# A change to a kernel

A Trainium2 kernel in raw Bass. Each change is traced through the code before it is run; then its result is given, and at the end why.

## The inputs

From the reference program:

~~~python
kernel_name = 'mk_adaln_d2_jaxref_r8_f7acf5'
~~~

The reference program's inputs, by name, type and shape:

~~~text
L0_attn_x: float32 [2, 1024, 256]
L0_attn_Wq: float32 [256, 256]
L0_attn_bq: float32 [256]
L0_attn_Wk: float32 [256, 256]
L0_attn_bk: float32 [256]
L0_attn_Wv: float32 [256, 256]
L0_attn_bv: float32 [256]
L0_ffn_gate_w: float32 [64, 256]
L0_ffn_gu_w: float32 [64, 128, 256]
L0_ffn_dp_w: float32 [64, 256, 64]
L0_ffn_sh_gate_w: float32 [64, 256]
L0_ffn_sh_up_w: float32 [64, 256]
L0_ffn_sh_down_w: float32 [256, 64]
L0_ffn_sh_gate1_w: float32 [1, 256]
L0_c: float32 [2, 256]
L0_wmod: float32 [256, 1536]
L1_attn_W_query: float32 [256, 256]
L1_attn_W_key: float32 [256, 256]
L1_attn_W_value: float32 [256, 256]
L1_attn_W_out: float32 [256, 256]
L1_attn_b_out: float32 [256]
L1_ffn_W_q: float32 [256, 128]
L1_ffn_keys: float32 [2, 64, 64]
L1_ffn_down_embed: float32 [512, 256]
L1_ffn_up_embed: float32 [512, 256]
L1_ffn_gate_w: float32 [256, 1024]
L1_ffn_up_w: float32 [256, 1024]
L1_ffn_down_w: float32 [1024, 256]
L1_c: float32 [2, 256]
L1_wmod: float32 [256, 1536]
~~~

## The kernel

This version passes the check below. Parts that the changes do not touch are left out, as marked.

~~~python
from contextlib import ExitStack
import concourse.bass as bass
from concourse import mybir
F32 = mybir.dt.float32
F32R = mybir.dt.float32r
BF16 = mybir.dt.bfloat16
U32 = mybir.dt.uint32
ALU = mybir.AluOpType
ACT = mybir.ActivationFunctionType
AX = mybir.AxisListType
P = 128
BATCH, SEQ, D = 2, 1024, 256
T = BATCH * SEQ
NT = T // P
TB = SEQ // P
KC = D // P
GW = 512
NG = T // GW
GB = SEQ // GW
EPS = 1e-5
E0, I0, TOPK = 64, 64, 8
PAIRS0 = E0 // 2 + 1
HEADS, HD = 16, 16
# ... lines 24 to 27 left out
SA, CA_, GA, SB_, CB, GB_ = range(6)
# ... lines 29 to 31 left out
C_ID, C_MS, C_MT, C_BLK, C_IOTA, C_RANK, C_SEL, C_SELR = 0, 128, 256, 384, 392, 456, 464, 976
C_N = 1104
def bc(ap, axis, n):
    v = ap.unsqueeze(axis)
    shape = list(v.shape)
    shape[axis] = n
    return v.to_broadcast(shape)
class Tick:
    def __init__(self, sem):
        self.sem, self.n = sem, 0
# ... lines 42 to 47 left out
def build(nc, a):
    ctx = ExitStack()
    held = []
    def sem(name):
        held.append(nc.alloc_semaphore(name=name))
        return held[-1]
# ... lines 54 to 57 left out
    def sb(stack, name, shape, dt=F32):
        return stack.enter_context(nc.sbuf_tensor(name, shape, dt))
    with ctx:
        wt_dram = nc.dram_tensor("router_weights_t", (2 * PAIRS0, T), F32, kind="Internal").ap()
        qk_dram = nc.dram_tensor("qk_parts", (2, 3, BATCH * D, SEQ), BF16, kind="Internal").ap()
        ctx_dram = nc.dram_tensor("context_t", (BATCH * HEADS * CXR, SEQ), F32, kind="Internal").ap()
        rz_dram = nc.dram_tensor("inverse_sums", (BATCH * HEADS, SEQ), F32, kind="Internal").ap()
        ps = ctx.enter_context(nc.psum_tensor("ps", [P, 8, GW], F32))
        consts = sb(ctx, "consts", [P, C_N])
# ... lines 67 to 70 left out
        h_lo = sb(ctx, "h_lo", [P, KC, T], F32R)
# ... lines 72 to 79 left out
        modc = sb(ctx, "modc", [P, 2, 12, BATCH])
        gtmp = sb(ctx, "gtmp", [P, 2, 2, 2, KC, BATCH])
# ... lines 82 to 89 left out
        def ln_pool(pool, ln, groups=range(NG)):
            for g in groups:
                pool.wait_ge(s_var, ln * NG + g + 1)
                nc.gpsimd.tensor_tensor(rstd[:, 4 * g:4 * g + 4], veps[:, 4 * g:4 * g + 4], half[:, 4 * g:4 * g + 4],
                                        ALU.pow).then_inc(s_rstd, 1)
        def ln_stats(g, link):
            for t in range(4 * g, 4 * g + 4):
                last = nc.vector.bn_stats(stats[:, t, :], x_tok[:, t, :])
            link(last)
            for t in range(4 * g, 4 * g + 4):
                last = nc.vector.bn_aggr(mv[:, t, :], stats[:, t, :])
            link(last)
            nc.vector.tensor_scalar(veps[:, 4 * g:4 * g + 4], mv[:, 4 * g:4 * g + 4, 1], EPS, None,
                                    ALU.add).then_inc(s_var, 1)
        def ln_rows(dve, g, ready, ln):
            dve.wait_ge(s_rstd, ln * NG + g + 1)
            for t in range(4 * g, 4 * g + 4):
                last = nc.vector.tensor_scalar(xn[:, t, :], x_tok[:, t, :], mv[:, t, 0:1], rstd[:, t:t + 1],
                                               ALU.subtract, ALU.mult)
            last.then_inc(ready, 1)
        def ln_transposes(g, bank):
            for c in range(KC):
                for j in range(4):
                    last = nc.tensor.transpose(ps[:, bank + c, j * P:(j + 1) * P],
                                               xn[:, 4 * g + j, c * P:(c + 1) * P], ident)
            return last
# ... lines 116 to 127 left out
        def low_h(pool, g, s_split):
            cols = slice(g * GW, (g + 1) * GW)
            pool.wait_ge(s_split, g + 1)
            return nc.gpsimd.tensor_tensor(h_lo[:, :, cols], h_t[:, :, cols], h_hi[:, :, cols].bitcast(F32),
                                           ALU.subtract)
        def chain(name, engine):
            tick = Tick(sem(name))
            def link(ins):
# ... lines 136 to 143 stand in the diff
            return last
        def guard(g, tmp, link):
            link(nc.vector.tensor_scalar(tmp[0], g, 0.0, 2.0, ALU.is_ge, ALU.mult))
# ... lines 147 to 161 stand in the diff
            wqkv = sb(st, "wqkv", [P, 3, KC, D])
            wq_hi = sb(st, "wqkv_hi", [P, 3, KC, D], F32R)
# ... lines 164 to 166 left out
            wmod = sb(st, "wmod", [P, KC, 6 * D])
# ... lines 168 to 174 left out
            probs_t = sb(st, "probs_t", [P, 2, SEQ])
            mx = sb(st, "mx", [P, NT])
            nmx = sb(st, "nmx", [P, NT])
            zs = sb(st, "zs", [P, NT])
# ... lines 179 to 186 stand in the diff
                 "a_wmod1")]
            s_proj, s_pev_a, s_pev_d, s_cb = [sem(n) for n in ("a_proj", "a_pev_act", "a_pev_dve", "a_cb")]
# ... lines 189 to 209 stand in the diff
                    nc.scalar.activation(csilu[:, :, :, :], cond[:, :, :, :], ACT.Silu).then_inc(s_csilu, 1)
                    act.wait_ge(s_wqkv, 48)
# ... lines 212 to 221 stand in the diff
                                                 bias=bqk[:, 0, m:m + 1]).then_inc(s_pev_a, 1)
                @block.vector
                def _(dve):
# ... lines 225 to 229 left out
                    dve.wait_ge(s_const, 16)
                    nc.vector.tensor_copy(cbf[:, :], consts[:, 0:384]).then_inc(s_cb, 1)
                    dve.wait_ge(s_x[0], 16)
                    ln_stats(0, link)
                    dve.wait_ge(s_x[1], 16)
                    ln_stats(1, link)
                    ln_rows(dve, 0, s_ln, 0)
# ... lines 237 to 243 stand in the diff
                            dve.wait_ge(s_x[g + 2], 16)
                            ln_stats(g + 2, link)
                        if g + 1 < NG:
                            ln_rows(dve, g + 1, s_ln, 0)
                        for m in range(KC):
                            dve.wait_ge(s_proj, 6 * g + 2 + m + 1)
                            nc.vector.tensor_scalar(kt[:, m, g * GW:(g + 1) * GW], ps[:, 4 + m, :],
                                                    bqk[:, 1, m:m + 1], None, ALU.add).then_inc(s_pev_d, 1)
                        for m in range(2):
                            dve.wait_ge(s_proj, 6 * g + 4 + m + 1)
# ... lines 254 to 259 stand in the diff
                    pool.wait_ge(s_half, 1)
                    ln_pool(pool, 0, range(2))
# ... lines 262 to 264 left out
                    for g in range(NG):
                        if g + 2 < NG:
                            ln_pool(pool, 0, (g + 2,))
                        low_h(pool, g, s_h).then_inc(s_hlo, 1)
# ... lines 269 to 276 stand in the diff
                            last = nc.tensor.matmul(ps[:, 1, b * D:(b + 1) * D], crep[:, b, k, :],
                                                    wmod[:, k, GA * D:(GA + 1) * D], start=k == 0, stop=k == KC - 1)
                    last.then_inc(s_modp, 1)
                    pe.wait_ge(s_modd, 1)
                    pe.wait_ge(s_const, 16)
                    pe.wait_ge(s_wqkv, 48)
                    pe.wait_ge(s_wlo, 1)
                    pe.wait_ge(s_ln, 1)
                    ln_transposes(0, 0).then_inc(s_lnt, 1)
                    for g in range(NG):
                        pe.wait_ge(s_h, g + 1)
                        for w in range(2):
                            for m in range(KC):
# ... lines 290 to 292 left out
                                for n, wt in enumerate((wq_hi, wq_lo)):
                                    for k in range(KC):
# ... lines 295 to 300 stand in the diff
                                for k in range(KC):
                                    last = nc.tensor.matmul(ps[:, 2 + 2 * w + m, :], wq_hi[:, w, k, m * P:(m + 1) * P],
# ... lines 303 to 311 stand in the diff
                            for i in range(2):
                                t = 4 * g + 2 * m + i
                                for n, (h, wt) in enumerate(((h_hi, wq_hi), (h_hi, wq_lo), (h_lo, wq_hi))):
                                    for k in range(KC):
                                        last = nc.tensor.matmul(ps[:, 6 + m, i * D:(i + 1) * D],
# ... lines 317 to 322 stand in the diff
            s_mod1 = sem("b_mod1")
            with nc.Block() as block:
                @block.sync
                def _(sp):
                    sp.dma_start(wmod[:, :, :], a["wmod1"].rearrange("(k p) n -> p k n", p=P)).then_inc(s_wmod1, 16)
                @block.tensor
                def _(pe):
                    def scores(t):
                        b, i = divmod(t, TB)
                        n = (i + 1) * P
                        if t >= 2:
                            pe.wait_ge(s_exp, t - 1)
# ... lines 335 to 358 left out
                    def values(t):
# ... lines 360 to 368 left out
                        last.then_inc(s_av, 1)
                    scores(0)
                    for t in range(NT):
                        if t + 1 < NT:
                            scores(t + 1)
                        if t:
# ... lines 375 to 381 stand in the diff
                @block.scalar
                def _(act):
                    for t in range(NT + 1):
                        if t < NT:
                            n = (t % TB + 1) * P
                            act.wait_ge(s_mx, t + 1)
                            if t >= 3:
                                act.wait_ge(s_pt, pt_count(t - 2) - 1)
                            nc.scalar.activation(probs[:, t % 3, 0:n],
                                                 ps[:, 2 * (t % 2):2 * (t % 2) + 2, :].rearrange("p a n -> p (a n)")[:, 0:n],
                                                 ACT.Exp, bias=nmx[:, t:t + 1], scale=D ** -0.5,
                                                 accum_out=zs[:, t:t + 1]).then_inc(s_exp, 1)
                        u = t - 1
                        if u in hi_blocks:
                            act.wait_ge(s_pt, pt_count(u) + 1)
                            if u >= 2:
                                act.wait_ge(s_av, u - 1)
# ... lines 399 to 401 left out
                def _(dve):
                    link = chain("b_dve", dve)
                    def output(u):
# ... lines 405 to 408 left out
                        nc.vector.tensor_tensor(x_tok[:, u, :], x_tok[:, u, :], att2[:, u % 2, :],
                                                ALU.add).then_inc(s_out, 1)
                    for t in range(NT + 1):
                        if t < NT:
# ... lines 413 to 417 left out
                            nc.vector.tensor_scalar(nmx[:, t:t + 1], mx[:, t:t + 1], -(D ** -0.5), None,
                                                    ALU.mult).then_inc(s_mx, 1)
                        if t >= 2:
                            output(t - 2)
                        if t >= 1:
# ... lines 423 to 425 left out
                            if u >= 2:
                                dve.wait_ge(s_av, u - 1)
# ... lines 428 to 436 stand in the diff
            E2 = E0 + 2
            gw = sb(st, "gate_w_t", [P, KC, E2])
            lg = sb(st, "logits", [P, NT, E2])
            lrep = sb(st, "lrep", [P, NT, E0])
            top = sb(st, "top", [P, NT, TOPK])
            ex = sb(st, "ex", [P, NT, E0])
            sel = sb(st, "sel", [P, NT, E0])
# ... lines 444 to 450 stand in the diff
            with nc.Block() as block:
                @block.sync
                def _(sp):
                    sp.dma_start(gw[:, :, :], a["gate0"].rearrange("(k p) e -> p k e", p=P)).then_inc(s_gw, 16)
                    for n, w in enumerate(("wq1", "wk1", "wv1")):
                        sp.dma_start(wqkv1[:, n], a[w].rearrange("(k p) n -> p k n", p=P)).then_inc(s_w1, 16)
# ... lines 457 to 463 stand in the diff
                        act.wait_ge(s_wtp, g + 1)
                        nc.scalar.copy(wt[:, g * GW:(g + 1) * GW], ps[0:E2, 6 + g % 2, :]).then_inc(s_wte, 1)
                    def exponentials(g):
                        act.wait_ge(s_exi, g + 1)
# ... lines 468 to 477 stand in the diff
                            .then_inc(s_lgc, 1)
# ... lines 479 to 489 left out
                def _(dve):
# ... lines 491 to 503 left out
                    def weigh(g):
# ... lines 505 to 511 left out
                        nc.vector.tensor_tensor(wts[:, ts, 0:E0], ex[:, ts, :], bc(zsum[:, ts], 2, E0),
                                                ALU.mult).then_inc(s_w, 1)
                    link(nc.vector.memset(wts[:, :, E0 + 1:E0 + 2], 0.0))
# ... lines 515 to 535 stand in the diff
                                            ALU.subtract)
                @block.tensor
                def _(pe):
# ... lines 539 to 547 left out
                    pe.wait_ge(s_ln, 1)
                    ln_transposes(0, 0).then_inc(s_lnt, 1)
                    for g in range(NG):
                        if g + 1 < NG:
                            pe.wait_ge(s_ln, g + 2)
# ... lines 553 to 569 left out
        def ffn(tag, layer, pairs, w_ap, weighted, side=None):
            with ExitStack() as st:
# ... lines 572 to 599 left out
                with nc.Block() as block:
                    @block.sync
                    def _(sp):
                        def load(b, q, slot):
                            fixed = isinstance(q, int)
                            first, rows_at = (q * P, q * 2) if fixed else (sp.snap(q * P), sp.snap(q * 2))
                            if not fixed or b or q >= 3:
                                sp.wait_ge(s_wlo, pairs_before(b, q) if fixed and q < 3 else
# ... lines 608 to 613 stand in the diff
                                        used = b * units
                                    sp.wait_ge(s_int, used)
                                rows = wt_dram[bass.ds(rows_at, 2), b * SEQ:(b + 1) * SEQ]
                                sp.dma_start(wbc[:, slot, :], bc(rows, 1, P // 2)).then_inc(wb_in[slot], 16)
# ... lines 618 to 626 left out
                    def _(pe):
                        def gate_up(b, u, s):
                            slot, g = s // 2, s % 2
                            cols = slice(b * SEQ + g * GW, b * SEQ + (g + 1) * GW)
# ... lines 631 to 642 left out
                        def down(b, u, s):
                            slot, g = s // 2, s % 2
                            fixed = isinstance(u, int)
# ... lines 646 to 688 left out
                    def _(act):
# ... lines 690 to 699 left out
                        def step(b, u, s):
                            if s % 2 == 0:
                                slot = (s // 2 + 1) % 3
# ... lines 703 to 813 left out
                                straight(b, u)
# ... lines 815 to 821 stand in the diff
        bo = sb(ctx, "bo", [P, KC])
        s_wo, s_z0, s_rz0, s_rst0, s_c0, s_rzb0 = [sem(f"f_{n}") for n in ("wo", "z0", "rz0", "rst0", "ctx0", "rzb0")]
        def load_sums(sp, b, ready):
            rows = ctx_dram.rearrange("(u r) n -> u r n", r=CXR)[b * HEADS:(b + 1) * HEADS, HD, :]
            sp.dma_start(z128[:, b, :], rows.rearrange("u (a n) -> u a n", a=P // HEADS)).then_inc(ready, 16)
        def load_context(sp, b, high, low, ready):
            rows = ctx_dram.rearrange("(u r) n -> u r n", r=CXR)
            for k in range(KC):
                u = b * HEADS + k * P // HD
                for dst, r in ((high, 0), (low, 32)):
                    sp.dma_start(dst[:, k, :], rows[u:u + P // HD, r:r + HD, :]).then_inc(ready, 16)
# ... lines 833 to 835 left out
        def spread_inverse(sp, b, dst, ready):
            for k in range(KC):
                u = b * HEADS + k * P // HD
                sp.dma_start(dst[:, k, :], bc(rz_dram[u:u + P // HD, :], 1, HD)).then_inc(ready, 16)
# ... lines 840 to 854 stand in the diff
            with nc.Block() as block:
                @block.sync
                def _(sp):
# ... lines 858 to 869 stand in the diff
                        act.wait_ge(s_lnt, g + 1)
                        ln_modulate(1, SA, CA_, g, 0)
                        high_h(1, SA, CA_, g, 0).then_inc(s_h, 1)
                    def second(j):
                        act.wait_ge(s_rest, j + 1)
# ... lines 875 to 880 stand in the diff
                                act.wait_ge(s_sts[j % 4], 48 * (j // 4))
                            nc.scalar.copy(part1[:, j % 4, :], ps[:, 2 + j % 4, :]).then_inc(s_p1, 1)
# ... lines 883 to 890 stand in the diff
                @block.vector
                def _(dve):
                    link = chain("e_dve", dve)
# ... lines 894 to 904 stand in the diff
                                dve.wait_ge(s_p3, j - 3)
                            nc.vector.tensor_tensor(rest[:, j % 4, :], ps[:, 2 + j % 4, :], part1[:, j % 4, :],
                                                    ALU.subtract).then_inc(s_rest, 1)
                        for t in range(4 * g, 4 * g + 4):
                            dve.wait_ge(s_vhi, t - t % 2 + 2)
                            last = nc.vector.tensor_tensor(v_tile(t)[:, :, 32:CXR], v_bank(t),
                                                           v_tile(t)[:, :, 0:HD].bitcast(F32), ALU.subtract)
                            if t % 2:
                                last.then_inc(s_v, 1)
# ... lines 914 to 932 stand in the diff
                    ln_transposes(0, 0).then_inc(s_lnt, 1)
                    for g in range(NG):
                        pe.wait_ge(s_h, g + 1)
                        for w in range(2):
                            for m in range(KC):
                                if g:
                                    pe.wait_ge(s_p1, 4 * (g - 1) + 2 * w + m + 1)
                                    pe.wait_ge(s_rest, 4 * (g - 1) + 2 * w + m + 1)
                                for n, wt in enumerate((wq_hi, wq_lo)):
                                    for k in range(KC):
# ... lines 943 to 948 stand in the diff
                                for k in range(KC):
                                    last = nc.tensor.matmul(ps[:, 2 + 2 * w + m, :], wq_hi[:, w, k, m * P:(m + 1) * P],
# ... lines 951 to 959 stand in the diff
                            for i in range(2):
                                t = 4 * g + 2 * m + i
                                for n, (h, wt) in enumerate(((h_hi, wq_hi), (h_hi, wq_lo), (h_lo, wq_hi))):
                                    for k in range(KC):
                                        last = nc.tensor.matmul(ps[:, 6 + m, i * D:(i + 1) * D],
                                                                h[:, k, t * P:(t + 1) * P], wt[:, 2, k, :],
                                                                start=n == 0 and k == 0, stop=n == 2 and k == KC - 1)
# ... lines 967 to 973 stand in the diff
            NTI = len(tiles)
# ... lines 975 to 977 left out
                     [(2, n - (NTI - EARLY))] if n >= NTI - EARLY else [] for n in range(NTI)]
# ... lines 979 to 998 stand in the diff
            def hi_count(u, n):
                own = [m for m in range(NTI) if (m in HI_DVE) == (n in HI_DVE)]
                return (s_hid if n in HI_DVE else s_hia), u * len(own) + (own.index(n) + 1)
# ... lines 1002 to 1007 left out
            def before(u, n, back):
                if n >= back:
                    return u, n - back
                return None if isinstance(u, int) and u == 0 else (u + (-1), n - back + NTI)
            with nc.Block() as block:
# ... lines 1013 to 1034 stand in the diff
                            load(it * 4 + (4 + s), s, it * (4 * NTI) + NTI * (1 + s))
                            store(it * 4 + (1 + s), (1 + s) % 2, it * 8 + 2 * (2 + s))
# ... lines 1037 to 1042 left out
                    for u in range(NU - 3, NU):
                        store(u, u % 2, 2 * u + 2)
                        if u == NU - 2:
                            sp.wait_ge(s_rz0, 1)
                            store_inverse(sp, 0, s_rst0)
                            sp.wait_ge(s_rst0, 16)
# ... lines 1049 to 1057 stand in the diff
                                continue
                            pool.wait_ge(*hi_count(u, n))
                            w = width(n)
                            nc.gpsimd.tensor_tensor(p_lo[:, n % RING, 0:w], ptile[:, n % RING, 0:w],
                                                    p_hi[:, n % RING, 0:w].bitcast(F32), ALU.subtract).then_inc(s_lop, 1)
# ... lines 1063 to 1068 left out
                def _(pe):
                    def s_item(w, u, sl, i):
                        half = (w * (TB + 1) + i) % 2
                        start = isinstance(u, int) and u == 0
                        if i < TB:
                            if i == 0:
                                pe.wait_ge(qk_in[sl], (u - sl) * (96 // 4) + 96)
# ... lines 1076 to 1112 left out
                    def av_tile(u, par, n):
                        g, j = tiles[n]
                        off = (max(4 * g, j) - 4 * g) * P
                        if n == 0:
                            pe.wait_ge(s_v, u + 1)
                        if j == 0 and not (isinstance(u, int) and u == 0):
                            pe.wait_ge(s_cx, u * 2 + (g - 1))
# ... lines 1120 to 1123 left out
                        last.then_inc(s_av, 1)
                    def unit(u, s):
                        for n in range(NTI):
                            st_tile(u, s % NS, n)
                            for v, i in ITEMS[n]:
                                if not isinstance(u, int) or u + v < NU:
                                    s_item((s + v) % 4, u + v, (s + v) % NS, i)
# ... lines 1131 to 1137 stand in the diff
                        s_item(1, 1, 1, i)
                    unit(0, 0)
# ... lines 1140 to 1147 left out
                def _(act):
                    def context(u, par, g):
                        act.wait_ge(s_av, u * NTI + (4 if g == 0 else NTI))
                        if g == 0 and not (isinstance(u, int) and u < 2):
                            act.wait_ge(s_cst[par], (u - par) * 8)
                        nc.scalar.copy(cx[:, par, g * GW:(g + 1) * GW], ps[0:CXR, 6 + g, :]).then_inc(s_cx, 1)
# ... lines 1154 to 1168 left out
                    def unit(u, s):
                        for n in range(NTI):
# ... lines 1171 to 1175 left out
                            nc.scalar.activation(ptile[:, n % RING, 0:w], ps[:, 4 + n % 2, 0:w], ACT.Exp,
                                                 scale=HD ** -0.5).then_inc(s_exp, 1)
# ... lines 1178 to 1192 left out
                    unit(NU - 1, 1)
                    high(NU - 1, NTI - 1)
# ... lines 1195 to 1201 stand in the diff
                        half = (w * (TB + 1) + i) % 2
                        k = (i + 1) * P
                        dve.wait_ge(s_si, u * (TB + 1) + (i + 1))
                        nc.vector.reduce_max(hmax[:, w % 2, i:i + 1],
                                             ps[:, 2 * half:2 * half + 2, :].rearrange("p a n -> p (a n)")[:, 0:k],
                                             AX.X).then_inc(s_mx, 1)
                    def link(ins, u, k):
                        ins.then_inc(s_dch, 1)
                        dve.wait_ge(s_dch, u * 3 + (1 + k + 1))
                    def minus_max(w, u):
                        m = hmax[:, w % 2, :]
                        parts = [mparts[:, KR + n * TB:KR + (n + 1) * TB] for n in range(3)]
                        dve.wait_ge(s_mx, u * TB + TB)
                        if not (isinstance(u, int) and u == 0):
                            dve.wait_ge(s_row, u)
# ... lines 1217 to 1275 left out
        with ExitStack() as keep:
# ... lines 1277 to 1280 left out
            with ExitStack() as mid:
                rt = sb(mid, "rt", [P, NT, 2, NKEY])
                with ExitStack() as st:
# ... lines 1284 to 1292 left out
                    s_w, s_emb, s_z, s_rz, s_rst, s_c, s_bg, s_o, s_gate, s_tr, s_add, s_cs, s_cn, s_ln, s_lnt, \
                        s_h, s_hhi, s_q, s_qe, s_r, s_rea, s_red = [sem(f"g_{n}") for n in
# ... lines 1295 to 1474 left out
                    def link(ins):
                        routing.inc(ins)
                        dve.wait_ge(routing.sem, routing.n)
# ... lines 1478 to 1546 left out
            with ExitStack() as st:
# ... lines 1548 to 1565 left out
                with nc.Block() as block:
# ... lines 1567 to 1608 left out
                    def _(dve):
                        link = chain("j_dve", dve)
                        nc.vector.tensor_copy(sel[:, :], consts[:, C_SEL:C_SEL + SELW]).then_inc(s_selr, 1)
                        for n in range(NT // 2):
                            cols = slice(n * 256, (n + 1) * 256)
# ... lines 1614 to 1622 left out
                        for j in range(units):
                            g, e = divmod(j, NE)
                            cols = slice(g * GW, (g + 1) * GW)
# ... lines 1626 to 1643 left out
                        def add(g):
# ... lines 1645 to 1665 left out
                    def _(pe):
# ... lines 1667 to 1681 left out
                        for j in range(units):
                            g, e = divmod(j, NE)
                            cols = slice(g * GW, (g + 1) * GW)
# ... lines 1685 to 1790 left out
~~~

## The check

Each version is built for the chip and then run in the instruction-level simulator with its race detector on. The run must end, and the outputs must be finite and agree with the reference within bounds. A version can fail by a data race, a semaphore race, a deadlock, NaN or inf, wrong values, a read of memory that it has not written, or a refusal by the build. The simulator fills memory that was never written with NaN and refuses most reads of bytes that still belong to an earlier tile.

## Change 1, to the kernel above

~~~diff
--- before.py
+++ after.py
@@ -136,8 +136,8 @@
                 tick.inc(ins)
                 engine.wait_ge(tick.sem, tick.n)
             return link
-        def mod_columns(layer, wmod, out):
-            for j in range(12):
+        def mod_columns(layer, wmod, out, chunks):
+            for j in chunks:
                 for k in range(KC):
                     last = nc.tensor.matmul(out[:, 2 * j:2 * j + 2], wmod[:, k, j * P:(j + 1) * P],
                                             csilu[:, layer, k, :], start=k == 0, stop=k == KC - 1)
@@ -147,15 +147,12 @@
             link(nc.vector.scalar_tensor_tensor(tmp[1], g, -1.0, g, ALU.mult, ALU.max))
             link(nc.vector.tensor_scalar(tmp[1], tmp[1], 0.25, None, ALU.max))
             link(nc.vector.scalar_tensor_tensor(g, tmp[0], -1.0, tmp[1], ALU.add, ALU.mult))
-        def mod_finish(layer, link, src):
-            m = modc[:, layer, :, :]
-            link(nc.vector.tensor_copy(m, src.rearrange("p (j b) -> p j b", b=BATCH)))
-            for n, which in enumerate((GA, GB_)):
-                guard(m[:, which * KC:(which + 1) * KC, :],
-                      (gtmp[:, layer, n, 0], gtmp[:, layer, n, 1]), link)
-            for which in (CA_, CB):
-                part = m[:, which * KC:(which + 1) * KC, :]
-                last = nc.vector.tensor_scalar(part, part, 1.0, None, ALU.add)
+        def mod_finish(layer, link, src, parts):
+            for part in parts:
+                m = modc[:, layer, 6 * part:6 * part + 6, :]
+                link(nc.vector.tensor_copy(m, src[:, 12 * part:12 * part + 12].rearrange("p (j b) -> p j b", b=BATCH)))
+                guard(m[:, 4:6, :], (gtmp[:, layer, part, 0], gtmp[:, layer, part, 1]), link)
+                last = nc.vector.tensor_scalar(m[:, 2:4, :], m[:, 2:4, :], 1.0, None, ALU.add)
             return last
         kept = len(held)
         with ExitStack() as st:
@@ -179,8 +176,9 @@
             rz = sb(st, "rz", [P, NT])
             att = sb(st, "att", [P, 2, D])
             att2 = sb(st, "att2", [P, 2, D])
-            s_const, s_cond, s_wmod, s_wqkv, s_bias = [sem(n) for n in
-                ("a_const", "a_cond", "a_wmod", "a_wqkv", "a_bias")]
+            s_const, s_cond, s_wqkv, s_bias, s_consts = [sem(n) for n in
+                ("a_const", "a_cond", "a_wqkv", "a_bias", "a_consts")]
+            s_wmods = [sem("a_wmod_att"), sem("a_wmod_ffn")]
             s_x = [sem(f"a_x{g}") for g in range(NG)]
             s_csilu, s_crep, s_modp, s_modd, s_ln, s_lnt, s_h, s_hlo, s_whi, s_wlo, s_wmod1 = [sem(n) for n in
                 ("a_csilu", "a_crep", "a_modp", "a_modd", "a_ln", "a_lnt", "a_h", "a_h_lo", "a_whi", "a_wlo",
@@ -189,21 +187,27 @@
             with nc.Block() as block:
                 @block.sync
                 def _(sp):
+                    def load_mod(n):
+                        cols = slice(n * 3 * D, (n + 1) * 3 * D)
+                        sp.dma_start(wmod[:, :, cols], a["wmod0"].rearrange("(k p) n -> p k n", p=P)[:, :, cols])\
+                            .then_inc(s_wmods[n], 16)
                     sp.dma_start(cond[:, :, :, :], a["cond"]).then_inc(s_cond, 16)
                     for g in range(NG):
                         sp.dma_start(x_tok[:, 4 * g:4 * g + 4, :],
                                      a["x"].rearrange("b (t p) d -> p (b t) d", p=P)[:, 4 * g:4 * g + 4, :])\
                             .then_inc(s_x[g], 16)
                         if g == 0:
-                            sp.dma_start(wmod[:, :, :], a["wmod0"].rearrange("(k p) n -> p k n", p=P))\
-                                .then_inc(s_wmod, 16)
-                            sp.dma_start(consts[:, :], a["consts"]).then_inc(s_const, 16)
+                            load_mod(0)
+                            sp.dma_start(consts[:, 0:C_BLK], a["consts"][:, 0:C_BLK]).then_inc(s_const, 16)
                             for n, w in enumerate(("wq0", "wk0", "wv0")):
                                 sp.dma_start(wqkv[:, n], a[w].rearrange("(k p) n -> p k n", p=P))\
                                     .then_inc(s_wqkv, 16)
                             sp.dma_start(bqk[:, 0, :], a["bq0"]).then_inc(s_bias, 16)
                             sp.dma_start(bqk[:, 1, :], a["bk0"]).then_inc(s_bias, 16)
                             sp.dma_start(bv[:, :], a["bv0"].unsqueeze(0).to_broadcast([P, D])).then_inc(s_bias, 16)
+                    load_mod(1)
+                    sp.dma_start(consts[:, C_BLK:], a["consts"][:, C_BLK:]).then_inc(s_consts, 16)
+                    sp.wait_ge(s_consts, 16)
                 @block.scalar
                 def _(act):
                     act.wait_ge(s_cond, 16)
@@ -212,10 +216,14 @@
                     nc.scalar.copy(wq_hi[:, :, :, :], wqkv[:, :, :, :]).then_inc(s_whi, 1)
                     act.wait_ge(s_modd, 1)
                     act.wait_ge(s_bias, 48)
-                    for g in range(NG):
+                    def modulate(g):
                         act.wait_ge(s_lnt, g + 1)
                         ln_modulate(0, SA, CA_, g, 0)
                         high_h(0, SA, CA_, g, 0).then_inc(s_h, 1)
+                    modulate(0)
+                    for g in range(NG):
+                        if g + 1 < NG:
+                            modulate(g + 1)
                         for m in range(KC):
                             act.wait_ge(s_proj, 6 * g + m + 1)
                             nc.scalar.activation(qt[:, m, g * GW:(g + 1) * GW], ps[:, 2 + m, :], ACT.Identity,
@@ -237,7 +245,7 @@
                     dve.wait_ge(s_modp, 1)
                     link(nc.vector.tensor_copy(ga[:, :, :], ps[:, 1, :].rearrange("p (b d) -> p b d", b=BATCH)))
                     guard(ga[:, :, :], (gat[:, 0], gat[:, 1]), link)
-                    mod_finish(0, link, ps[:, 0, 0:24]).then_inc(s_modd, 1)
+                    mod_finish(0, link, ps[:, 0, 0:24], (0,)).then_inc(s_modd, 1)
                     dve.wait_ge(s_bias, 48)
                     for g in range(NG):
                         if g + 2 < NG:
@@ -254,6 +262,8 @@
                             nc.vector.tensor_copy(vtok[:, 4 * g + 2 * m:4 * g + 2 * m + 2, :],
                                                   ps[:, 6 + m, :].rearrange("p (t d) -> p t d", t=2))\
                                 .then_inc(s_pev_d, 1)
+                    dve.wait_ge(s_modp, 2)
+                    mod_finish(0, link, ps[:, 0, 0:24], (1,))
                 @block.gpsimd
                 def _(pool):
                     nc.gpsimd.memset(half[:, :], -0.5).then_inc(s_half, 1)
@@ -269,8 +279,8 @@
                 @block.tensor
                 def _(pe):
                     pe.wait_ge(s_csilu, 1)
-                    pe.wait_ge(s_wmod, 16)
-                    mod_columns(0, wmod, ps[:, 0, 0:24])
+                    pe.wait_ge(s_wmods[0], 16)
+                    mod_columns(0, wmod, ps[:, 0, 0:24], range(6))
                     pe.wait_ge(s_crep, 1)
                     for b in range(BATCH):
                         for k in range(KC):
@@ -295,6 +305,9 @@
                                         nc.tensor.matmul(ps[:, 2 + 2 * w + m, :], wt[:, w, k, m * P:(m + 1) * P],
                                                          h_hi[:, k, g * GW:(g + 1) * GW],
                                                          start=n == 0 and k == 0, stop=False)
+                        if g + 1 < NG:
+                            pe.wait_ge(s_ln, g + 2)
+                            ln_transposes(g + 1, 0).then_inc(s_lnt, 1)
                         pe.wait_ge(s_hlo, g + 1)
                         for w in range(2):
                             for m in range(KC):
@@ -303,9 +316,6 @@
                                                             h_lo[:, k, g * GW:(g + 1) * GW],
                                                             start=False, stop=k == KC - 1)
                                 last.then_inc(s_proj, 1)
-                        if g + 1 < NG:
-                            pe.wait_ge(s_ln, g + 2)
-                            ln_transposes(g + 1, 0).then_inc(s_lnt, 1)
                         for m in range(2):
                             if g:
                                 pe.wait_ge(s_pev_d, 4 * (g - 1) + 2 + m + 1)
@@ -317,6 +327,8 @@
                                                                 h[:, k, t * P:(t + 1) * P], wt[:, 2, k, :],
                                                                 start=n == 0 and k == 0, stop=n == 2 and k == KC - 1)
                             last.then_inc(s_proj, 1)
+                    pe.wait_ge(s_wmods[1], 16)
+                    mod_columns(0, wmod, ps[:, 0, 0:24], range(6, 12)).then_inc(s_modp, 1)
             s_sc, s_mx, s_exp, s_pt, s_ptd, s_pta, s_av, s_out = [sem(n) for n in
                 ("b_scores", "b_max", "b_exp", "b_pt", "b_pt_dve", "b_pt_act", "b_av", "b_out")]
             hi_blocks = [t for t in range(NT) if t % TB >= 4]
@@ -375,7 +387,7 @@
                             values(t - 1)
                         transposes(t)
                     pe.wait_ge(s_wmod1, 16)
-                    mod_columns(1, wmod, ps[:, 0, 0:24]).then_inc(s_mod1, 1)
+                    mod_columns(1, wmod, ps[:, 0, 0:24], range(12)).then_inc(s_mod1, 1)
                     values(NT - 1)
                 def pt_count(t):
                     return t + len([u for u in hi_blocks if u < t]) + 1
@@ -428,9 +440,11 @@
                             nc.vector.tensor_copy(probs_t[:, u % 2, 0:n], ps[:, 4, 0:n]).then_inc(s_ptd, 1)
                             link(nc.vector.reciprocal(rz[:, u:u + 1], zs[:, u:u + 1]))
                     dve.wait_ge(s_mod1, 1)
-                    mod_finish(1, link, ps[:, 0, 0:24])
+                    mod_finish(1, link, ps[:, 0, 0:24], (0, 1))
                     output(NT - 1)
         wqkv1 = sb(ctx, "wqkv1", [P, 3, KC, D])
+        rzb0 = sb(ctx, "rzb0", [P, KC, SEQ])
+        wt = rzb0[:, :, :].rearrange("p k n -> p (k n)")[0:E0 + 2, :]
         wq1_hi = sb(ctx, "wqkv1_hi", [P, 3, KC, D], F32R)
         wq1_lo = sb(ctx, "wqkv1_lo", [P, 3, KC, D], F32R)
         with ExitStack() as st:
@@ -444,7 +458,6 @@
             wts = sb(st, "wts", [P, NT, E2])
             zsum = sb(st, "zsum", [P, NT])
             esg = sb(st, "esg", [P, NT])
-            wt = sb(st, "w_t", [E2, T])
             s_gw, s_ln, s_lnt, s_hhi, s_lg, s_lgc, s_exi, s_exd, s_w, s_wtp, s_wte, s_wst, s_w1, s_w1hi, s_h = \
                 [sem(f"c_{n}") for n in ("gw", "ln", "lnt", "h_hi", "lg", "lgc", "exin", "exd", "w", "wtp", "wte",
                                          "wst", "w1", "w1hi", "h")]
@@ -457,7 +470,6 @@
                     for g in range(NG):
                         sp.wait_ge(s_wte, g + 1)
                         sp.dma_start(wt_dram[:, g * GW:(g + 1) * GW], wt[:, g * GW:(g + 1) * GW]).then_inc(s_wst, 16)
-                    sp.wait_ge(s_wst, 16 * NG)
                 @block.scalar
                 def _(act):
                     def weights_out(g):
@@ -468,10 +480,14 @@
                         nc.scalar.activation(ex[:, 4 * g:4 * g + 4, :], ex[:, 4 * g:4 * g + 4, :], ACT.Exp)
                         nc.scalar.activation(esg[:, 4 * g:4 * g + 4], lg[:, 4 * g:4 * g + 4, E0], ACT.Exp,
                                              scale=-1.0).then_inc(s_exd, 1)
-                    for g in range(NG):
+                    def modulate(g):
                         act.wait_ge(s_lnt, g + 1)
                         ln_modulate(0, SB_, CB, g, 2 * (g % 2)).then_inc(s_h, 1)
                         high_h(0, SB_, CB, g, 2 * (g % 2)).then_inc(s_hhi, 1)
+                    modulate(0)
+                    for g in range(NG):
+                        if g + 1 < NG:
+                            modulate(g + 1)
                         act.wait_ge(s_lg, g + 1)
                         nc.scalar.copy(lg[:, 4 * g:4 * g + 4, :],
                                        ps[:, 4 + g % 2, 0:4 * E2].rearrange("p (t e) -> p t e", t=4))\
@@ -515,21 +531,23 @@
                     ln_stats(0, link)
                     ln_stats(1, link)
                     ln_rows(dve, 0, s_ln, 1)
+                    ln_stats(2, link)
+                    ln_rows(dve, 1, s_ln, 1)
                     for g in range(NG):
+                        if g + 3 < NG:
+                            ln_stats(g + 3, link)
                         if g + 2 < NG:
-                            ln_stats(g + 2, link)
-                        if g + 1 < NG:
-                            ln_rows(dve, g + 1, s_ln, 1)
+                            ln_rows(dve, g + 2, s_ln, 1)
                         if g:
                             weigh(g - 1)
                         choose(g)
                     weigh(NG - 1)
                 @block.gpsimd
                 def _(pool):
-                    ln_pool(pool, 1, range(2))
+                    ln_pool(pool, 1, range(3))
                     for g in range(NG):
-                        if g + 2 < NG:
-                            ln_pool(pool, 1, (g + 2,))
+                        if g + 3 < NG:
+                            ln_pool(pool, 1, (g + 3,))
                         low_h(pool, g, s_hhi)
                     pool.wait_ge(s_w1hi, 1)
                     nc.gpsimd.tensor_tensor(wq1_lo[:, :, :, :], wqkv1[:, :, :, :], wq1_hi[:, :, :, :].bitcast(F32),
@@ -608,6 +626,8 @@
                                            q + (b * pairs - 2))
                             sp.dma_start(raw[:, slot, :], w_ap[bass.ds(first, P), :]).then_inc(raw_in[slot], 16)
                             if weighted:
+                                if fixed and b == 0 and q == 0:
+                                    sp.wait_ge(s_wst, 16 * NG)
                                 if not fixed or b or q >= 3:
                                     used = q * 2 + (b * units - 4)
                                     if fixed and b and q < 3:
@@ -815,7 +835,6 @@
         ffn("d", 0, PAIRS0, a["moe"], True)
         recycle(kept)
         cxt0, cxl0 = h_t[:, :, SEQ:], h_t[:, :, 0:SEQ]
-        rzb0 = sb(ctx, "rzb0", [P, KC, SEQ])
         z128 = sb(ctx, "z128", [P, BATCH, P])
         rz128 = sb(ctx, "rz128", [P, BATCH, P])
         wo = sb(ctx, "wo", [P, KC, D])
@@ -840,15 +859,27 @@
         with ExitStack() as vst_:
           vs = sb(vst_, "v_halves", [P, BATCH * HEADS, TB, CXR], F32R)
           ones = sb(vst_, "ones", [P, BATCH * HEADS * TB])
+          NS = 4
+          qs = sb(vst_, "qs", [P, NS, SEQ], BF16)
+          ks = sb(vst_, "ks", [P, NS, SEQ], BF16)
+          mparts = sb(vst_, "mparts", [P, P], BF16)
+          qk_in = [sem(f"f_qk{i}") for i in range(NS)]
+          s_sts = [sem(f"e_st{i}") for i in range(4)]
+          def load_qk(sp, row, slot):
+              for r, n in ((0, 3), (3 * HD, 2), (5 * HD, 1)):
+                  sp.dma_start(qs[r:r + n * HD, slot, :],
+                               qk_dram[0, 0:n, bass.ds(row, HD), :]).then_inc(qk_in[slot], 16)
+                  sp.dma_start(ks[r:r + n * HD, slot, :],
+                               bc(qk_dram[1, 3 - n, bass.ds(row, HD), :], 0, n)).then_inc(qk_in[slot], 16)
           with ExitStack() as st:
             part1 = sb(st, "part1", [P, 4, GW], BF16)
             part2 = sb(st, "part2", [P, 4, GW], BF16)
             part3 = sb(st, "part3", [P, 4, GW], BF16)
             rest = sb(st, "rest", [P, 4, GW])
             wq_hi, wq_lo = wq1_hi, wq1_lo
-            s_ln, s_lnt, s_h, s_hlo, s_proj, s_p1, s_rest, s_p2, s_p3, s_vhi, s_v, s_gap = [sem(f"e_{n}") for n in
-                ("ln", "lnt", "h", "h_lo", "proj", "p1", "rest", "p2", "p3", "vhi", "v", "gap")]
-            s_sts = [sem(f"e_st{i}") for i in range(4)]
+            s_ln, s_lnt, s_h, s_hlo, s_proj, s_p1, s_rest, s_p2, s_p3, s_vhi, s_v, s_fill = [sem(f"e_{n}") for n in
+                ("ln", "lnt", "h", "h_lo", "proj", "p1", "rest", "p2", "p3", "vhi", "v", "fill")]
+            gap = vs[:, :, :, HD:32].rearrange("p u t d -> p (u t) d")
             NJ = 4 * NG
             v_tile = lambda t: vs[:, (t // TB) * HEADS:(t // TB + 1) * HEADS, t % TB, :]
             v_bank = lambda t: ps[:, 6 + (t % 4) // 2, (t % 2) * D:(t % 2 + 1) * D].rearrange("p (h d) -> p h d", h=HEADS)
@@ -858,12 +889,16 @@
                     for j in range(NJ):
                         g, w, m = j // 4, (j // 2) % 2, j % 2
                         b, col = g // GB, (g % GB) * GW
+                        if j == 12:
+                            for i in range(4):
+                                sp.wait_ge(s_sts[i], 48 * 2)
+                            sp.wait_ge(s_fill, 1)
+                            for u in range(NS):
+                                load_qk(sp, u * HD, u)
                         sp.wait_ge(s_p3, j + 1)
                         for n, part in enumerate((part1, part2, part3)):
                             sp.dma_start(qk_dram[w, n, b * D + m * P:b * D + (m + 1) * P, col:col + GW],
                                          part[:, j % 4, :]).then_inc(s_sts[j % 4], 16)
-                    for i in range(4):
-                        sp.wait_ge(s_sts[i], 48 * (NJ // 4))
                 @block.scalar
                 def _(act):
                     def modulate(g):
@@ -875,6 +910,8 @@
                         nc.scalar.copy(part2[:, j % 4, :], rest[:, j % 4, :]).then_inc(s_p2, 1)
                     modulate(0)
                     for g in range(NG):
+                        if g + 1 < NG:
+                            modulate(g + 1)
                         for j in range(4 * g, 4 * g + 4):
                             act.wait_ge(s_proj, 6 * g + j % 4 + 1)
                             if j >= 4:
@@ -883,8 +920,6 @@
                             if j % 4:
                                 second(j - 1)
                         second(4 * g + 3)
-                        if g + 1 < NG:
-                            modulate(g + 1)
                         for t in range(4 * g, 4 * g + 4):
                             act.wait_ge(s_proj, 6 * g + 4 + (t % 4) // 2 + 1)
                             nc.scalar.copy(v_tile(t)[:, :, 0:HD], v_bank(t)).then_inc(s_vhi, 1)
@@ -894,11 +929,16 @@
                     ln_stats(0, link)
                     ln_stats(1, link)
                     ln_rows(dve, 0, s_ln, 2)
+                    ln_rows(dve, 1, s_ln, 2)
+                    nc.vector.memset(ks[:, :, :], 1.0)
+                    nc.vector.memset(qs[:, :, :], 0.0).then_inc(s_fill, 1)
+                    link(nc.vector.memset(ones[:, :], 1.0))
+                    nc.vector.memset(gap.bitcast(F32)[:, :, 1:], 0.0)
+                    nc.vector.tensor_copy(gap[:, :, 0], ones[:, :])
                     for g in range(NG):
                         if g + 2 < NG:
                             ln_stats(g + 2, link)
-                        if g + 1 < NG:
-                            ln_rows(dve, g + 1, s_ln, 2)
+                            ln_rows(dve, g + 2, s_ln, 2)
                         for j in range(4 * g, 4 * g + 4):
                             dve.wait_ge(s_p1, j + 1)
                             if j >= 4:
@@ -914,19 +954,17 @@
                 @block.gpsimd
                 def _(pool):
                     ln_pool(pool, 2, range(2))
-                    gap = vs[:, :, :, HD:32].rearrange("p u t d -> p (u t) d")
+                    low_h(pool, 0, s_h).then_inc(s_hlo, 1)
                     for g in range(NG):
                         if g + 2 < NG:
                             ln_pool(pool, 2, (g + 2,))
-                        low_h(pool, g, s_h).then_inc(s_hlo, 1)
+                        if g + 1 < NG:
+                            low_h(pool, g + 1, s_h).then_inc(s_hlo, 1)
                         for j in range(4 * g, 4 * g + 4):
                             pool.wait_ge(s_p2, j + 1)
                             nc.gpsimd.tensor_tensor(part3[:, j % 4, :], rest[:, j % 4, :], part2[:, j % 4, :],
                                                     ALU.subtract).then_inc(s_p3, 1)
-                    nc.gpsimd.memset(gap.bitcast(F32), 0.0).then_inc(s_gap, 1)
-                    nc.gpsimd.memset(ones[:, :], 1.0).then_inc(s_gap, 1)
-                    pool.wait_ge(s_gap, 2)
-                    nc.gpsimd.tensor_copy(gap[:, :, 0], ones[:, :])
+                    nc.gpsimd.memset(mparts[:, :], 0.0)
                 @block.tensor
                 def _(pe):
                     pe.wait_ge(s_ln, 1)
@@ -943,6 +981,9 @@
                                         nc.tensor.matmul(ps[:, 2 + 2 * w + m, :], wt[:, w, k, m * P:(m + 1) * P],
                                                          h_hi[:, k, g * GW:(g + 1) * GW],
                                                          start=n == 0 and k == 0, stop=False)
+                        if g + 1 < NG:
+                            pe.wait_ge(s_ln, g + 2)
+                            ln_transposes(g + 1, 0).then_inc(s_lnt, 1)
                         pe.wait_ge(s_hlo, g + 1)
                         for w in range(2):
                             for m in range(KC):
@@ -951,9 +992,6 @@
                                                             h_lo[:, k, g * GW:(g + 1) * GW],
                                                             start=False, stop=k == KC - 1)
                                 last.then_inc(s_proj, 1)
-                        if g + 1 < NG:
-                            pe.wait_ge(s_ln, g + 2)
-                            ln_transposes(g + 1, 0).then_inc(s_lnt, 1)
                         for m in range(2):
                             if g:
                                 pe.wait_ge(s_v, 2 * (g - 1) + m + 1)
@@ -967,7 +1005,6 @@
                             last.then_inc(s_proj, 1)
           with ExitStack() as st:
             NU = BATCH * HEADS
-            NS = 4
             KR = 6 * HD
             KM = KR + 3 * TB
             tiles = [(0, j) for j in range(4)] + [(1, j) for j in range(8)]
@@ -979,20 +1016,16 @@
             LAG = 5
             HI_DVE = (1, 4, 7, 10)
             LO_DVE = (2, 5, 8)
-            qs = sb(st, "qs", [P, NS, SEQ], BF16)
-            ks = sb(st, "ks", [P, NS, SEQ], BF16)
             vnow = sb(st, "v_now", [P, 2, TB, CXR], F32R)
             ptile = xn[:, :, :].rearrange("p (r a) d -> p r (a d)", a=2)
             p_hi = h_hi[:, :, :].rearrange("p k (r n) -> p (k r) n", n=GW)
             p_lo = h_lo[:, :, :].rearrange("p k (r n) -> p (k r) n", n=GW)
             hmax = sb(st, "hmax", [P, 2, TB])
             hrest = sb(st, "hrest", [P, TB])
-            mparts = sb(st, "mparts", [P, P], BF16)
             blk = sb(st, "blk", [P, TB], BF16)
             cx = sb(st, "cx", [CXR, 2, SEQ])
-            qk_in = [sem(f"f_qk{i}") for i in range(NS)]
-            s_init, s_v, s_si, s_mx, s_mp, s_row, s_st, s_exp, s_av, s_cx, s_hia, s_hid, s_lop, s_lod, s_dch = [
-                sem(f"f_{n}") for n in ("init", "v", "s", "mx", "mp", "row", "st", "exp", "av", "cx", "hi_act",
+            s_v, s_si, s_mx, s_mp, s_row, s_st, s_exp, s_av, s_cx, s_hia, s_hid, s_lop, s_lod, s_dch = [
+                sem(f"f_{n}") for n in ("v", "s", "mx", "mp", "row", "st", "exp", "av", "cx", "hi_act",
                                         "hi_dve", "lo_pool", "lo_dve", "dve")]
             s_cst = [sem("f_cst0"), sem("f_cst1")]
             s_seen = sem("f_seen")
@@ -1013,22 +1046,16 @@
                 @block.sync
                 def _(sp):
                     def load(u, slot, used):
-                        row = u * HD if isinstance(u, int) else sp.snap(u * HD)
-                        if used is not None:
-                            sp.wait_ge(s_st, used)
-                        for r, n in ((0, 3), (3 * HD, 2), (5 * HD, 1)):
-                            sp.dma_start(qs[r:r + n * HD, slot, :],
-                                         qk_dram[0, 0:n, bass.ds(row, HD), :]).then_inc(qk_in[slot], 16)
-                            sp.dma_start(ks[r:r + n * HD, slot, :],
-                                         bc(qk_dram[1, 3 - n, bass.ds(row, HD), :], 0, n)).then_inc(qk_in[slot], 16)
+                        row = sp.snap(u * HD)
+                        sp.wait_ge(s_st, used)
+                        load_qk(sp, row, slot)
                     def store(u, par, count):
                         row = u * CXR if isinstance(u, int) else sp.snap(u * CXR)
                         sp.wait_ge(s_cx, count)
                         sp.sem_inc(s_seen, 1)
                         sp.dma_start(ctx_dram[bass.ds(row, CXR), :], cx[:, par, :]).then_inc(s_cst[par], 16)
-                    sp.wait_ge(s_init, 2)
-                    for u in range(4):
-                        load(u, u, None)
+                    for i in range(4):
+                        sp.wait_ge(s_sts[i], 48 * NG)
                     store(0, 0, 2)
                     with sp.Fori(0, (NU - 4) // 4) as it:
                         for s in range(4):
@@ -1049,9 +1076,6 @@
                             spread_inverse(sp, 0, rzb0, s_rzb0)
                 @block.gpsimd
                 def _(pool):
-                    nc.gpsimd.memset(ks[:, :, :], 1.0).then_inc(s_init, 1)
-                    nc.gpsimd.memset(qs[:, :, :], 0.0).then_inc(s_init, 1)
-                    nc.gpsimd.memset(mparts[:, :], 0.0).then_inc(s_init, 1)
                     def lows(u):
                         for n in range(NTI):
                             if n in LO_DVE:
@@ -1131,7 +1155,6 @@
                             at = before(u, n, LAG)
                             if at:
                                 av_tile(at[0], s % 2 if n >= LAG else (s + 1) % 2, at[1])
-                    pe.wait_ge(s_init, 3)
                     for i in range(TB + 1):
                         s_item(0, 0, 0, i)
                     for i in range(EARLY):
@@ -1195,7 +1218,6 @@
                     context(NU - 1, 1, 1)
                 @block.vector
                 def _(dve):
-                    dve.wait_ge(s_init, 3)
                     nc.vector.tensor_copy(blk[:, :], consts[:, C_BLK:C_BLK + TB]).then_inc(s_dch, 1)
                     dve.wait_ge(s_dch, 1)
                     def maxima(w, u, i):
~~~

### Trace

1. Hunks in order.
   - `mod_columns` and `mod_finish` take chunks and parts: bank 0 columns 0:24, `modc`, `gtmp`.
   - Phase a: two `wmod` loads on `s_wmods`, two `consts` loads (`s_const`, `s_consts`). ACT modulates g+1 early, PE transposes g+1 (banks 0, 1) before the low matmuls, and the second half of the mod work is a tail under `s_modp` 2.
   - Phase b: calls with `range(12)` and `(0, 1)`.
   - `rzb0` is allocated earlier and `wt` is a view of it. The `s_wst` wait moves into `ffn`.
   - Phase c: ACT, DVE and Pool run one group further ahead.
   - Phase e: `qs`, `ks`, `mparts`, `qk_in`, `s_sts` move to `vst_`. `load_qk` runs at j == 12, the `qs` and `ks` fills move to DVE (`s_fill`), and the end wait on `s_sts` is removed.
   - Phase f: `s_init` is removed; sync now waits for `s_sts` 48 * NG at its start.

2. Chunk indices. Part 0 is columns 0..5: SA 0:2, CA_ 2:4, GA 4:6. Part 1 gives SB_ 6:8, CB 8:10, GB_ 10:12. The slices `m[:, 4:6, :]` and `m[:, 2:4, :]` match, and `gtmp[:, layer, part, 0]` is [P, KC, BATCH]. The first `wmod` half covers 0:768, and the crep matmuls read `GA * D` = 512 to 768, inside it.

3. Does the tail `mod_columns(…, range(6, 12))` collide with an ACT read of bank 0? PE passed `s_hlo` 4, which Pool signals after `s_h` 4, which ACT raises after its last modulate. ACT is finished with the bank. DVE waits for `s_modp` 2. Closed.

4. `consts` beyond column 384: the printed phase a readers are `consts[:, 0:384]` and `ident`. The rest is waited for by `sp.wait_ge(s_consts, 16)` before the block ends.

5. Phase a order. At g = 0, PE passes `s_h` 1, issues the high matmuls, waits `s_ln` 2 (DVE gives it before its `s_proj` waits), and transposes to `s_lnt` 2. ACT `modulate(1)` then runs before its `s_proj` 1 wait. PE overwrites banks 0 and 1 only after `s_h` g+1. At g = 3 neither side has a further group. The open groups are in banks 2 to 5, so a transpose in bank 0 or 1 clears none of their bits. No cycle.

6. `wt`: KC * SEQ = 2048 = T columns, 66 partitions. The stores may still run when phase c ends, but `rzb0` is on `ctx` and stays allocated. `sp.wait_ge(s_wst, 16 * NG)` precedes the first `wt_dram` read on the sync queue, given that q 0 of b 0 is loaded first. The view outlives the block, so no other tensor takes its bytes.

7. Phase c. DVE: stats 0, 1, rows 0, stats 2, rows 1, then g = 0: stats 3, rows 2; g = 1: rows 3. Pool: rstd for 0 to 2, then group 3 before `low_h(0)`. Counts NG+1 to NG+4 are met. The remaining ACT and PE lines of the loop are left out, so their exact lag cannot be traced.

8. Phase e order. PE at g waits for `s_hlo` g+1. Pool gives 1 before its loop and g+2 in trip g after `s_h` g+2. That comes from ACT `modulate(g + 1)`, needing `s_lnt` g+2, which PE raises before its `s_hlo` wait. Rows 2 and 3 come at g = 0 and 1, with rstd from the same Pool trips. No cycle.

9. Loads at j == 12. `s_sts[i]` ≥ 96 could be met by round j = 8..11 instead of the first two? ACT waits `s_sts[j % 4]` ≥ 48 * 2 before writing `part1` for j = 8..11, so those stores are issued after 96 was reached. Stores j = 0..7 cover batch 0, all columns; the loads read rows 0 to 63, while later stores write rows from 256. `s_fill` orders the fills first: it is on the second memset of the same in-order DVE queue. Six loads give 96, the value PE waits for. Closed.

10. The gap fill. `ones` is linked before `tensor_copy(gap[:, :, 0], ones[:, :])`; the zero memset covers 1:, disjoint. `mparts` is filled before the block ends.

11. Space in phase e, bytes: consts 4416, five 16 KiB tensors 81920 (taking `x_tok`, `xn`, `h_t`, `h_hi` and `h_lo` as such), three weight tensors 18432, `rzb0` 8192, `z128` and `rz128` 2048, `wo` 2048, `vs` 49152 (CXR = 48), `ones` 1024, `qs` and `ks` 16384, `mparts` 256, parts 12288, `rest` 8192. The sum is 204352, against about 212992 usable per the Trainium skill's SBUF page. About 8.4 KiB remains for small and unseen tensors, so it probably fits.

12. Who frees the sources of the last stores? `part1`, `part2`, `part3` sit in the inner `st` of phase e. Stores for j = 12..15 are issued after `sp.wait_ge(s_p3, j + 1)`. For these the only completion wait was the removed `for i in range(4): sp.wait_ge(s_sts[i], 48 * (NJ // 4))`; ACT's reuse wait stops at `48 * 3` for j = 15, which covers stores 3, 7 and 11. So the block ends with store 15 issued but not known complete.

13. What takes those bytes? The inner stack closes, and phase f opens another on top of the same `vst_`. With freed space reused from the same start: `vnow` 2 * 8 * 48 * 4 = 3072 bytes, `hmax` 64, `hrest` 32, `blk` 16 at about 3168, then `cx` 8192. `part1` occupied 0:4096, with slot 3 at 3072:4096. `blk` therefore lies in slot 3, the source of store 15, and `cx` runs over the rest of `part1`, `part2` and part of `part3`.

14. Is the first write ordered behind store 15? DVE in phase f formerly began with `dve.wait_ge(s_init, 3)`, itself behind the old end wait. Now its first instruction is `nc.vector.tensor_copy(blk[:, :], …)` with no wait. The new wait for `s_sts` 192 is on the sync queue only, and `blk` does not wait for sync. The block boundary orders engine instructions; the Trainium skill's DMA page says that only the full completion increment shows that a transfer is done. The new `sp.wait_ge(s_consts, 16)` in phase a would also be needless if a block end drained transfers. The DVE write and the DMA read are unordered.

15. Other phase f items: sync waits for all `s_sts` before loading units from 4 on, so `qk_dram` reads are covered. Removing `s_init` is harmless for `qs` and `ks`, since PE waits for `qk_in`.

16. Weighing: the groups run ahead consistently and the early loads hold. The fault found is reuse of the `part1` bytes by `blk` (and `vnow`, `cx`) while the last stores may still read them. It is met at the start of phase f on any schedule a happens-before check examines. The remaining doubt is where the allocator puts `blk` and what a block end implies. The forecast is a data race.

Verdict before the run: it fails with a data race (chance of passing: 27 in 100).

### Result

The version failed with a data race.

~~~text
RaceCondition: Single-core race (core 0)
WRITE(v_now) without proper synchronization with prior op READ(part1) that updates e_st0 to 160, but this WRITE only waited on e_st0 >= 144 since its last clear or decrement (16 increments before that are not counted). The prior op is SDMA packets on HWDGE queue of SP (qSPDynamicHW) engines 0,1,2,3,4,5,6,7,8,9,10,11,12,13,14,15 (#216 on engine 0).
Prior Instruction I-3152 :  SP DMACopy wait:S[e_p3]>=13 out=[dt.bfloat16@qk_parts_set+262656:[[1024, 128], [1, 512]]] in=[dt.bfloat16@part1_set:[[2048, 128], [1, 512]]] queue=qSPDynamicHW mode=Copy oob_is_err=True cce_op=AluOpType.bypass single_packet=False ant_dge_precooked=True  update:S[e_st0]+=16
Current Instruction I-5276 : ACT TensorCopy out=[dt.float32r@v_now_set:[[768, 128], [1, 384]]] in=[dt.float32r@v_halves_set:[[12288, 128], [1, 384]]]  update:S[f_v]++1
~~~

## Trying a fix

Steps 12 to 14 found this. The message's `e_st0` 160 is store 12, reading `part1` slot 0; ACT's own wait stopped at 144. Here the writer is ACT's copy into `v_now`. The repair must complete all stores before `st` closes; one wait protects `v_now`, `blk` and `cx` together.

~~~diff
--- before.py
+++ after.py
@@ -900,4 +900,6 @@
                             sp.dma_start(qk_dram[w, n, b * D + m * P:b * D + (m + 1) * P, col:col + GW],
                                          part[:, j % 4, :]).then_inc(s_sts[j % 4], 16)
+                    for i in range(4):
+                        sp.wait_ge(s_sts[i], 48 * (NJ // 4))
                 @block.scalar
                 def _(act):
~~~

Each `s_sts[i]` receives four rounds of 48, so 192 is reached exactly and covers every read of `part1`, `part2` and `part3` before the block ends. The early loads use `qk_in` and persistent tensors, so they may remain in flight. The later waits for 192 are redundant but satisfied. No space or semaphore is added. A second fault in the left-out lines of the last phases is the remaining risk. Chance of passing: 88 in 100.

The patched version passed the check.

The run confirms in the simulator that holding phase e open until 192 removes the race; the patched version was not run on a chip. It cures the fault by putting back the removed lines. "The repair must complete all stores before `st` closes" is too strong: waits ahead of the first writes to the reused bytes would also do. The patch gives up the overlap of the last stores with phase f's start, where sync's `48 * NG` loop is now redundant.

## Why change 1 failed

The rule, from the Trainium skill's DMA page, is that only the full completion increment shows that a transfer is done. Before the change the end wait on `s_sts` kept all of phase f behind the stores. The removed `s_init` never counted them: Pool raised it inside phase f. A chip could store `v_now` data into `qk_dram`; not run.

The trace in hindsight. Steps 12 to 14 decided it: the removed end wait, the reuse wait that stops one round short, and the freed `part` bytes taken by phase f tensors. The trace argued the case for slot 3 and put `blk` first and `vnow` second. The `blk` address rested on an assumed layout, and the message does not confirm that pair; the patched version orders it anyway. The message's strides confirm `CXR` = 48 and 3072 bytes for `vnow`. The result settles that a block end does not wait for these sync-queue transfers in the simulator. Step 6 assumed the left-out call order in `ffn`, and step 7 left the lag in phase c untraced; the patched version's pass supports both in the simulator.

To carry over. When a wait for outgoing DMAs at the end of a block is removed or moved to one queue, check which tensors those DMAs read, when their stack frees them, and whether every engine that writes the reused bytes is ordered after the full completion count.
